# A change to a kernel

A Trainium2 kernel in raw Bass. Each change is traced through the code before it is run; then its result is given, and at the end why.

## The inputs

From the reference program:

~~~python
kernel_name = 'mk_cond_resid_d1_seqx_r2_0a40cd'
_drawn_inputs = setup_inputs
def setup_inputs(seed: int=0):
    np.random.seed(seed)
    _w = jnp.asarray
    def _rec_inputs():
        import jax
        import jax.numpy as jnp
        _rk = jax.random.key(seed)
        x = -0.000125 + 0.9999 * jax.random.normal(jax.random.fold_in(_rk, 1), (8, 512, 512), jnp.float32)
        _lenS = 512 - jax.random.randint(jax.random.fold_in(_rk, 7), (8,), 0, max(1, 512 // 4) + 1, jnp.int32)
        _lenS2 = 512 - jax.random.randint(jax.random.fold_in(_rk, 8), (8,), 0, max(1, 512 // 4) + 1, jnp.int32)
        cond_1024 = -0.00493535 + 1.00056 * jax.random.normal(jax.random.fold_in(_rk, 11), (8, 512), jnp.float32)
        return (x, cond_1024)
    x, cond_1024 = _rec_inputs()
    def _L0_cond_setup():
        import jax, jax.numpy as jnp
        import numpy as np
        INPUT_DIM = 512
        LATENT_DIM = 512
        key = jax.random.key(seed)
        ks = jax.random.split(key, 8)
        B, T = (64, 256)
        concat_dim = INPUT_DIM + LATENT_DIM
        s = lambda fan_in: 1.0 / np.sqrt(fan_in)
        return {'x': jax.random.normal(ks[0], (B, T, INPUT_DIM), dtype=jnp.float32), 'h0': jax.random.normal(ks[1], (B, LATENT_DIM), dtype=jnp.float32), 'w_W': jax.random.uniform(ks[2], (concat_dim, 2 * LATENT_DIM), jnp.float32, -s(concat_dim), s(concat_dim)), 'w_b': jax.random.uniform(ks[3], (2 * LATENT_DIM,), jnp.float32, -s(concat_dim), s(concat_dim)), 'wx_W': jax.random.uniform(ks[4], (INPUT_DIM, LATENT_DIM), jnp.float32, -s(INPUT_DIM), s(INPUT_DIM)), 'wx_b': jax.random.uniform(ks[5], (LATENT_DIM,), jnp.float32, -s(INPUT_DIM), s(INPUT_DIM)), 'wh_W': jax.random.uniform(ks[6], (LATENT_DIM, LATENT_DIM), jnp.float32, -s(LATENT_DIM), s(LATENT_DIM)), 'wh_b': jax.random.uniform(ks[7], (LATENT_DIM,), jnp.float32, -s(LATENT_DIM), s(LATENT_DIM))}
    _L0_cond_all = _L0_cond_setup()
    _L0_cond_in = {k: v for k, v in _L0_cond_all.items() if k in ('w_W', 'w_b', 'wx_W', 'wx_b', 'wh_W', 'wh_b')}
    del _L0_cond_all
    return {'x': x, 'cond_1024': cond_1024, 'L0_cond_w_W': _L0_cond_in['w_W'], 'L0_cond_w_b': _L0_cond_in['w_b'], 'L0_cond_wx_W': _L0_cond_in['wx_W'], 'L0_cond_wx_b': _L0_cond_in['wx_b'], 'L0_cond_wh_W': _L0_cond_in['wh_W'], 'L0_cond_wh_b': _L0_cond_in['wh_b']}
def setup_inputs(seed=0):
    import zlib
    import numpy as np
    out = dict(_drawn_inputs(seed))
    spreads = {}
    factors = {'L0_cond_w_b': 25.789, 'L0_cond_wx_b': 2.765, 'L0_cond_wh_b': 5.617}
    for name, (base, spread) in spreads.items():
        noise = np.random.default_rng([zlib.crc32(name.encode()), seed]).standard_normal(out[name].shape)
        drawn = base * np.exp(spread * noise) if base else spread * noise
        out[name] = jnp.asarray(drawn.astype(out[name].dtype))
    for name, factor in factors.items():
        out[name] = (out[name] * factor).astype(out[name].dtype)
    return out
~~~

## The kernel

This version passes the check below.

~~~python
import concourse.bass as bass
from concourse import mybir
from contextlib import ExitStack
F32 = mybir.dt.float32
BF16 = mybir.dt.bfloat16
ALU = mybir.AluOpType
ACT = mybir.ActivationFunctionType
AX = mybir.AxisListType
P = 128
Q = 32
def build(nc, x, h0, w_h, w_x, b_x, b_h, out):
    KC, T, B = x.shape[1], x.shape[2], x.shape[3]
    D = KC * P
    GATES = 3
    R, M, Z = range(GATES)
    N = GATES * D
    PARTS = 3
    STEPS = 16
    BLOCKS = T // STEPS
    TOK = STEPS * B
    UNITS = GATES * KC
    Y_HALF = STEPS // 2
    S = STEPS - 1
    TILES = P // Q
    GROUPS = ((R, M, Z),)
    GROUP_OF = {g: (n, group.index(g)) for n, group in enumerate(GROUPS) for g in group}
    x_list = [(u, k) for u in range(UNITS) for k in range(KC)]
    X_PER_STEP = len(x_list) // STEPS
    X_PLAN = [x_list[X_PER_STEP * s:X_PER_STEP * (s + 1)] for s in range(STEPS)]
    X_ENDS = [[u for u, k in plan if k == KC - 1] for plan in X_PLAN]
    PITCH = 2 * B + Q
    ctx = ExitStack()
    with ctx:
        def sb(name, shape, dt):
            return ctx.enter_context(nc.sbuf_tensor(name, shape, dt))
        def sem(name):
            return ctx.enter_context(nc.semaphore(name))
        x_sb = sb("x_sb", [P, KC, T * B], F32)
        wx = sb("wx", [P, KC, UNITS, P], F32)
        wh_rest = sb("wh_rest", [P, KC, N], F32)
        wh = sb("wh", [P, PARTS, KC, TILES, GATES, P], BF16)
        bias_x = sb("bias_x", [P, UNITS], F32)
        bias_h = sb("bias_h", [P, KC], F32)
        xg = sb("xg", [P, 2, STEPS, GATES, KC, B], F32)
        h = sb("h", [P, STEPS, KC, PARTS, B], F32)
        y = sb("y", [P, KC, STEPS, B], F32)
        terms = sb("terms", [P, GATES, KC, PITCH], F32)
        pre_r = sb("pre_r", [P, KC, B], F32)
        pre_z = sb("pre_z", [P, KC, B], F32)
        hm = sb("hm", [P, KC, B], F32)
        r_gate = sb("r_gate", [P, KC, B], F32)
        z_gate = sb("z_gate", [P, KC, B], F32)
        one_minus_z = sb("one_minus_z", [P, KC, B], F32)
        r_hm = sb("r_hm", [P, KC, B], F32)
        m_pre = sb("m_pre", [P, KC, B], F32)
        n_tanh = sb("n_tanh", [P, KC, B], F32)
        zn = sb("zn", [P, KC, B], F32)
        zh = sb("zh", [P, KC, B], F32)
        ps = ctx.enter_context(nc.psum_tensor("ps", [P, 8, 512], F32))
        X_BANK = 6
        h_flat = h[:, :, :, :, :].bitcast(BF16).rearrange("p s c a b -> p s c (a b)")
        def h_top(part, s):
            return h_flat[:, s, :, part * 2 * B + 1:(part + 1) * 2 * B:2]
        wh_flat = wh[:, :, :, :, :, :].rearrange("p a k j g n -> p a k (j g n)")
        def first_term(g):
            return B if g == M else 0
        def transposed(g):
            at = first_term(g) + B
            return terms[:, g, :, at:at + Q]
        def summed(g):
            at = first_term(g)
            return terms[:, g, :, at:at + (1 + PARTS) * B].rearrange("p c (s b) -> p c b s", b=B)
        def product_of(g):
            n, i = GROUP_OF[g]
            return ps[:, n, i * P:(i + 1) * P].rearrange("p (c q) -> p c q", q=Q)
        bias_loaded = sem("bias_loaded")
        h0_loaded = sem("h0_loaded")
        wh_loaded = [sem(f"wh_loaded{k}") for k in range(KC)]
        wx_loaded = sem("wx_loaded")
        x_loaded = sem("x_loaded")
        y_stored = sem("y_stored")
        first_cut = [sem(f"first_cut{k}") for k in range(KC)]
        next_cut = [sem(f"next_cut{k}") for k in range(KC)]
        rest_left = [sem(f"rest_left{k}") for k in range(KC)]
        start_rest = sem("start_rest")
        ps_cleared = sem("ps_cleared")
        group_done = [sem(f"group_done{n}") for n in range(len(GROUPS))]
        x_product = sem("x_product")
        turned = [sem(f"turned{g}") for g in range(GATES)]
        r_summed = sem("r_summed")
        z_summed = sem("z_summed")
        hm_ready = sem("hm_ready")
        r_ready = sem("r_ready")
        z_ready = sem("z_ready")
        r_hm_ready = sem("r_hm_ready")
        m_pre_ready = sem("m_pre_ready")
        tanh_ready = sem("tanh_ready")
        zh_ready = sem("zh_ready")
        zn_ready = sem("zn_ready")
        h_written = sem("h_written")
        rest1_written = sem("rest1_written")
        h_ready = sem("h_ready")
        x_placed = sem("x_placed")
        bh_placed = sem("bh_placed")
        xg_ready = sem("xg_ready")
        y_early = sem("y_early")
        y_late = sem("y_late")
        block = ctx.enter_context(nc.Block())
        def held(eng, value):
            return value if isinstance(value, int) else eng.snap(value)
        @block.sync
        def _(sp):
            sp.sem_inc(y_stored, 16)
            sp.dma_start(h[:, S, :, 0, :], h0).then_inc(h0_loaded, 16)
            sp.dma_start(bias_x[:, :], b_x).then_inc(bias_loaded, 16)
            sp.dma_start(bias_h[:, :], b_h).then_inc(bias_loaded, 16)
            x_flat = x.rearrange("p c t b -> p c (t b)")
            out_flat = out.rearrange("p c t b -> p c (t b)")
            def load_wh(k):
                sp.dma_start(wh_rest[:, k, :], w_h[:, k, :]).then_inc(wh_loaded[k], 16)
            for i in range(2):
                sp.dma_start(x_sb[:, :, i * TOK:(i + 1) * TOK], x_flat[:, :, i * TOK:(i + 1) * TOK])\
                    .then_inc(x_loaded, 16)
            for k in range(KC // 2):
                load_wh(k)
            for k in range(KC):
                sp.dma_start(wx[:, k, :, :], w_x[:, k, :, :]).then_inc(wx_loaded, 16)
            for k in range(KC // 2, KC):
                load_wh(k)
            with sp.Fori(2, BLOCKS) as i:
                sp.wait_ge(x_loaded, sp.snap(i * 16))
                cols = bass.ds(sp.snap(i * TOK), TOK)
                sp.dma_start(x_sb[:, :, cols], x_flat[:, :, cols]).then_inc(x_loaded, 16)
            sp.wait_ge(x_loaded, BLOCKS * 16)
            sp.sem_inc(x_loaded, 16)
            with sp.Fori(0, BLOCKS) as i:
                done = sp.snap(i + 2)
                sp.wait_ge(y_early, done)
                sp.wait_ge(y_late, done)
                sp.dma_start(out_flat[:, :, bass.ds(sp.snap(i * TOK), TOK)],
                             y[:, :, :, :].rearrange("p c t b -> p c (t b)")).then_inc(y_stored, 16)
            sp.wait_ge(y_stored, 16 * (BLOCKS + 1))
        @block.tensor
        def _(pe):
            def x_products(plan, i_next, unit0):
                for u, k in plan:
                    if k == 0 and not (isinstance(unit0, int) and unit0 + u < 2):
                        pe.wait_ge(xg_ready, unit0 + (u - 1))
                    cols = slice(0, TOK) if isinstance(i_next, int) else bass.ds(i_next * TOK, TOK)
                    mm = pe.matmul(ps[:, X_BANK + u % 2, 0:TOK], wx[:, k, u, :], x_sb[:, k, cols],
                                   start=(k == 0), stop=(k == KC - 1))
                    if k == KC - 1:
                        mm.then_inc(x_product, 1)
            def h_products(n, group, s):
                wide = len(group) * P
                for k in range(KC):
                    for part in range(PARTS):
                        for j in range(TILES):
                            at = (j * GATES + group[0]) * P
                            mm = pe.matmul(ps[Q * j:Q * j + PARTS * B, n, 0:wide],
                                           h_flat[:, s - 1 if s else S, k, 1::2],
                                           wh_flat[:, part, k, at:at + wide],
                                           start=(k == 0 and part == 0),
                                           stop=(k == KC - 1 and part == PARTS - 1),
                                           tile_position=(0, Q * j))
                mm.then_inc(group_done[n], 1)
            def step(t0, s):
                nxt = held(pe, t0 + (s + 1))
                pe.wait_ge(h_ready, nxt)
                for n, group in enumerate(GROUPS):
                    h_products(n, group, s)
            pe.wait_ge(x_loaded, 2 * 16)
            pe.wait_ge(wx_loaded, KC * 16)
            x_products(x_list, 0, 0)
            for k in range(KC):
                pe.wait_ge(first_cut[k], 1)
                pe.wait_ge(next_cut[k], PARTS - 1)
            pe.wait_ge(ps_cleared, 1)
            with nc.Fori(0, BLOCKS - 1, engines=(mybir.EngineType.PE,), hint_back_edge=True) as i:
                t0 = pe.snap(i * STEPS)
                nxt_block = pe.snap(i + 1)
                unit0 = pe.snap(i * UNITS + UNITS)
                pe.wait_ge(x_loaded, pe.snap(t0 + 3 * 16))
                for s in range(STEPS):
                    step(t0, s)
                    x_products(X_PLAN[s], nxt_block, unit0)
            for s in range(STEPS):
                step(STEPS * (BLOCKS - 1), s)
        @block.scalar
        def _(act):
            def empty(u, which, unit0):
                g, c = divmod(u, KC)
                act.wait_ge(bias_loaded, 2 * 16)
                act.wait_ge(x_product, unit0 + (u + 1))
                dst = xg[:, which, :, g, c, :].rearrange("p a t b -> p (a t) b")
                act.activation(dst, ps[:, X_BANK + u % 2, 0:TOK].rearrange("p (t b) -> p t b", b=B),
                               ACT.Identity, bias=bias_x[:, u:u + 1]).then_inc(xg_ready, 1)
            def step(t0, s, other, unit0, last):
                nxt = held(act, t0 + (s + 1))
                act.wait_ge(r_summed, nxt)
                act.activation(r_gate[:, :, :], pre_r[:, :, :], ACT.Sigmoid).then_inc(r_ready, 1)
                act.wait_ge(z_summed, nxt)
                act.activation(one_minus_z[:, :, :], pre_z[:, :, :], ACT.Sigmoid, scale=-1.0)
                act.activation(z_gate[:, :, :], pre_z[:, :, :], ACT.Sigmoid).then_inc(z_ready, 1)
                act.wait_ge(m_pre_ready, nxt)
                act.activation(n_tanh[:, :, :], m_pre[:, :, :], ACT.Tanh).then_inc(tanh_ready, 1)
                if not last:
                    for u in X_ENDS[s]:
                        empty(u, other, unit0)
            act.wait_ge(bias_loaded, 2 * 16)
            act.activation(n_tanh[:, :, 0], bias_h[:, :], ACT.Sigmoid)
            bh = bias_h[:, :].unsqueeze(2).to_broadcast([P, KC, B])
            act.activation(terms[:, M, :, B:2 * B], bh, ACT.Copy).then_inc(bh_placed, 1)
            def cut_part(part, k):
                act.wait_ge(rest_left[k], part)
                act.activation(wh[:, part, k].rearrange("p j g n -> p (j g n)"), wh_rest[:, k, :], ACT.Copy)\
                    .then_inc(next_cut[k], 1)
            for part, k in ((1, 0), (1, 1), (2, 0), (2, 1)):
                cut_part(part, k)
            cuts = {5: [(1, 2)], 8: [(1, 3), (2, 2)], 10: [(2, 3)]}
            for u in range(UNITS):
                empty(u, slice(0, 1), 0)
                for part, k in cuts.get(u, []):
                    cut_part(part, k)
            with nc.Fori(0, BLOCKS - 1, engines=(mybir.EngineType.Activation,), hint_back_edge=True) as i:
                t0 = act.snap(i * STEPS)
                other = bass.ds(act.snap((i + 1) % 2), 1)
                unit0 = act.snap(i * UNITS + UNITS)
                for s in range(STEPS):
                    step(t0, s, other, unit0, False)
            for s in range(STEPS):
                step(STEPS * (BLOCKS - 1), s, None, None, True)
        @block.vector
        def _(dve):
            def turn(g, nxt):
                dve.wait_ge(group_done[GROUP_OF[g][0]], nxt)
                dve.transpose(transposed(g), product_of(g)).then_inc(turned[g], 1)
            def sum_up(g, dst, done, nxt):
                dve.wait_ge(turned[g], nxt)
                dve.tensor_reduce(dst[:, :, :], summed(g), AX.X, ALU.add).then_inc(done, 1)
            def step(t0, i, s):
                nxt = held(dve, t0 + (s + 1))
                if s == 0:
                    dve.wait_ge(y_early, held(dve, i + 1))
                if s == Y_HALF:
                    dve.wait_ge(y_late, held(dve, i + 1))
                dve.wait_ge(x_placed, nxt)
                turn(R, nxt)
                sum_up(R, pre_r, r_summed, nxt)
                turn(M, nxt)
                sum_up(M, hm, hm_ready, nxt)
                turn(Z, nxt)
                dve.wait_ge(r_ready, nxt)
                dve.wait_ge(hm_ready, nxt)
                dve.tensor_tensor(r_hm[:, :, :], r_gate[:, :, :], hm[:, :, :], ALU.mult).then_inc(r_hm_ready, 1)
                sum_up(Z, pre_z, z_summed, nxt)
                dve.wait_ge(r_hm_ready, nxt)
                dve.tensor_tensor(m_pre[:, :, :], r_hm[:, :, :], terms[:, M, :, 0:B], ALU.add)\
                    .then_inc(m_pre_ready, 1)
                dve.wait_ge(tanh_ready, nxt)
                dve.tensor_tensor(zn[:, :, :], one_minus_z[:, :, :], n_tanh[:, :, :], ALU.mult).then_inc(zn_ready, 1)
                dve.wait_ge(zh_ready, nxt)
                dve.wait_ge(zn_ready, nxt)
                dve.tensor_tensor(h[:, s, :, 0, :], zn[:, :, :], zh[:, :, :], ALU.add).then_inc(h_written, 1)
                dve.wait_ge(h_written, nxt)
                dve.tensor_tensor(h[:, s, :, 1, :], h[:, s, :, 0, :], h_top(0, s), ALU.subtract)\
                    .then_inc(rest1_written, 1)
                dve.wait_ge(rest1_written, nxt)
                dve.tensor_tensor(h[:, s, :, 2, :], h[:, s, :, 1, :], h_top(1, s), ALU.subtract).then_inc(h_ready, 1)
            dve.memset(ps[:, 0:len(GROUPS), :], 0.0).then_inc(ps_cleared, 1)
            dve.wait_ge(h0_loaded, 16)
            dve.tensor_tensor(h[:, S, :, 1, :], h[:, S, :, 0, :], h_top(0, S), ALU.subtract).then_inc(start_rest, 1)
            dve.wait_ge(start_rest, 1)
            dve.tensor_tensor(h[:, S, :, 2, :], h[:, S, :, 1, :], h_top(1, S), ALU.subtract).then_inc(h_ready, 1)
            def take_off(part, k):
                dve.tensor_tensor(wh_rest[:, k, :], wh_rest[:, k, :], wh[:, part, k].rearrange("p j g n -> p (j g n)"),
                                  ALU.subtract).then_inc(rest_left[k], 1)
            for k in range(KC):
                dve.wait_ge(wh_loaded[k], 16)
                dve.tensor_copy(wh[:, 0, k].rearrange("p j g n -> p (j g n)"), wh_rest[:, k, :]).then_inc(first_cut[k], 1)
                dve.wait_ge(first_cut[k], 1)
                take_off(0, k)
                if k % 2:
                    for k1 in (k - 1, k):
                        dve.wait_ge(next_cut[k1], 1)
                        take_off(1, k1)
            dve.wait_ge(bh_placed, 1)
            with nc.Fori(0, BLOCKS - 1, engines=(mybir.EngineType.DVE,), hint_back_edge=True) as i:
                t0 = dve.snap(i * STEPS)
                for s in range(STEPS):
                    step(t0, i, s)
            for s in range(STEPS):
                step(STEPS * (BLOCKS - 1), BLOCKS - 1, s)
        @block.gpsimd
        def _(pool):
            def place_x(which, s):
                pool.tensor_copy(terms[:, :, :, 0:B],
                                 xg[:, which, s].rearrange("p a g c b -> p (a g) c b")).then_inc(x_placed, 1)
            def add_x(s0, base, early_or_late):
                cols = base + s0 * B
                xs = x_sb[:, :, cols:cols + Y_HALF * B] if isinstance(cols, int) else \
                    x_sb[:, :, bass.ds(cols, Y_HALF * B)]
                pool.tensor_tensor(y[:, :, s0:s0 + Y_HALF, :], xs.rearrange("p c (t b) -> p c t b", b=B),
                                   h[:, s0:s0 + Y_HALF, :, 0, :].rearrange("p t c b -> p c t b"), ALU.add)\
                    .then_inc(early_or_late, 1)
            def step(t0, s, this, other, unit0, last):
                nxt = held(pool, t0 + (s + 1))
                pool.wait_ge(z_ready, nxt)
                pool.tensor_tensor(zh[:, :, :], z_gate[:, :, :], h[:, s - 1 if s else S, :, 0, :], ALU.mult)\
                    .then_inc(zh_ready, 1)
                if s < S:
                    pool.wait_ge(m_pre_ready, nxt)
                    place_x(this, s + 1)
                elif not last:
                    pool.wait_ge(xg_ready, unit0 + UNITS)
                    pool.wait_ge(m_pre_ready, nxt)
                    place_x(other, 0)
                if s % Y_HALF == Y_HALF - 1:
                    if s == Y_HALF - 1:
                        pool.wait_ge(y_stored, held(pool, t0 + 16))
                    pool.wait_ge(x_loaded, 16)
                    pool.wait_ge(h_written, nxt)
                    add_x(s + 1 - Y_HALF, t0 * B, y_early if s < Y_HALF else y_late)
            pool.sem_inc(y_early, 1)
            pool.sem_inc(y_late, 1)
            pool.wait_ge(xg_ready, UNITS)
            place_x(slice(0, 1), 0)
            with nc.Fori(0, BLOCKS - 1, engines=(mybir.EngineType.Pool,), hint_back_edge=True) as i:
                t0 = pool.snap(i * STEPS)
                this = bass.ds(pool.snap(i % 2), 1)
                other = bass.ds(pool.snap((i + 1) % 2), 1)
                unit0 = pool.snap(i * UNITS + UNITS)
                for s in range(STEPS):
                    step(t0, s, this, other, unit0, False)
            final = slice((BLOCKS - 1) % 2, (BLOCKS - 1) % 2 + 1)
            for s in range(STEPS):
                step(STEPS * (BLOCKS - 1), s, final, None, None, True)
def kernel(x, cond_1024, L0_cond_w_W, L0_cond_w_b, L0_cond_wx_W, L0_cond_wx_b, L0_cond_wh_W, L0_cond_wh_b):
    import numpy as np
    import concourse.bacc as bacc
    from concourse.bass_utils import run_bass_kernel_spmd
    x, cond = np.asarray(x), np.asarray(cond_1024)
    w_W, wx_W, wh_W = np.asarray(L0_cond_w_W), np.asarray(L0_cond_wx_W), np.asarray(L0_cond_wh_W)
    w_b, wx_b, wh_b = np.asarray(L0_cond_w_b), np.asarray(L0_cond_wx_b), np.asarray(L0_cond_wh_b)
    B, T, D = x.shape
    KC = D // P
    J = P // Q
    def by_partition(a, axis):
        a = np.moveaxis(a, axis, 0)
        a = a.reshape(J, KC, Q, *a.shape[1:]).swapaxes(1, 2)
        return a.reshape(P, KC, *a.shape[3:])
    def gates(rz, m):
        return [rz[..., 0:D], m, rz[..., D:2 * D]]
    rows_h = by_partition(np.stack(gates(w_W[D:], wh_W), 1), 0)
    rows_x = by_partition(np.stack(gates(w_W[:D], wx_W), 1), 0)
    arrays = {
        "x": np.ascontiguousarray(by_partition(x, 2).transpose(0, 1, 3, 2)),
        "h0": np.ascontiguousarray(by_partition(cond, 1)),
        "w_h": np.ascontiguousarray(rows_h.reshape(P, KC, 3, J, P).transpose(0, 1, 3, 2, 4).reshape(P, KC, 3 * D)),
        "w_x": np.ascontiguousarray(rows_x.reshape(P, KC, 3, J, KC, Q).transpose(0, 1, 2, 4, 3, 5)
                                    .reshape(P, KC, 3 * KC, P)),
        "b_x": np.ascontiguousarray(by_partition(np.stack(gates(w_b, wx_b), 1), 0).transpose(0, 2, 1)
                                    .reshape(P, 3 * KC)),
        "b_h": np.ascontiguousarray(by_partition(wh_b, 0)),
    }
    nc = bacc.Bacc("TRN2", target_bir_lowering=False, num_devices=1)
    args = {n: nc.dram_tensor(f"in_{n}", a.shape, F32, kind="ExternalInput").ap() for n, a in arrays.items()}
    out = nc.dram_tensor("out_h", (P, KC, T, B), F32, kind="ExternalOutput").ap()
    build(nc, out=out, **args)
    r = run_bass_kernel_spmd(nc, [{f"in_{n}": a for n, a in arrays.items()}], core_ids=[0])
    got = r.results[0]["out_h"]
    got = got.reshape(J, Q, KC, T, B).transpose(4, 3, 0, 2, 1)
    return np.ascontiguousarray(got.reshape(B, T, D))
~~~

## The check

Each version is built for the chip and then run in the instruction-level simulator with its race detector on. The run must end, and the outputs must be finite and agree with the reference within bounds. A version can fail by a data race, a semaphore race, a deadlock, NaN or inf, wrong values, a read of memory that it has not written, or a refusal by the build. The simulator fills memory that was never written with NaN and refuses most reads of bytes that still belong to an earlier tile.

## Change 1, to the kernel above

~~~diff
--- before.py
+++ after.py
@@ -15,6 +15,9 @@
     R, M, Z = range(GATES)
     N = GATES * D
     PARTS = 3
+    HALVES = 2
+    HC = KC // HALVES
+    HB = HC * B
     STEPS = 16
     BLOCKS = T // STEPS
     TOK = STEPS * B
@@ -22,57 +25,61 @@
     Y_HALF = STEPS // 2
     S = STEPS - 1
     TILES = P // Q
-    GROUPS = ((R, M, Z),)
-    GROUP_OF = {g: (n, group.index(g)) for n, group in enumerate(GROUPS) for g in group}
+    RM = 2 * P
     x_list = [(u, k) for u in range(UNITS) for k in range(KC)]
     X_PER_STEP = len(x_list) // STEPS
     X_PLAN = [x_list[X_PER_STEP * s:X_PER_STEP * (s + 1)] for s in range(STEPS)]
     X_ENDS = [[u for u, k in plan if k == KC - 1] for plan in X_PLAN]
-    PITCH = 2 * B + Q
+    PITCH = B + Q
+    SLOTS = PARTS + 1
+    TRI = 3
+    REGION = HB * TRI
+    HALF = PARTS * REGION + 2
     ctx = ExitStack()
     with ctx:
         def sb(name, shape, dt):
             return ctx.enter_context(nc.sbuf_tensor(name, shape, dt))
         def sem(name):
             return ctx.enter_context(nc.semaphore(name))
+        def halves(name):
+            return [sem(f"{name}{o}") for o in range(HALVES)]
         x_sb = sb("x_sb", [P, KC, T * B], F32)
         wx = sb("wx", [P, KC, UNITS, P], F32)
         wh_rest = sb("wh_rest", [P, KC, N], F32)
-        wh = sb("wh", [P, PARTS, KC, TILES, GATES, P], BF16)
+        wh = sb("wh", [P, PARTS, KC, N], BF16)
         bias_x = sb("bias_x", [P, UNITS], F32)
         bias_h = sb("bias_h", [P, KC], F32)
         xg = sb("xg", [P, 2, STEPS, GATES, KC, B], F32)
-        h = sb("h", [P, STEPS, KC, PARTS, B], F32)
+        h_0 = sb("h_0", [P, KC, B], F32)
+        h = sb("h", [P, STEPS, HALVES, HALF], F32)
         y = sb("y", [P, KC, STEPS, B], F32)
-        terms = sb("terms", [P, GATES, KC, PITCH], F32)
         pre_r = sb("pre_r", [P, KC, B], F32)
-        pre_z = sb("pre_z", [P, KC, B], F32)
-        hm = sb("hm", [P, KC, B], F32)
-        r_gate = sb("r_gate", [P, KC, B], F32)
-        z_gate = sb("z_gate", [P, KC, B], F32)
-        one_minus_z = sb("one_minus_z", [P, KC, B], F32)
-        r_hm = sb("r_hm", [P, KC, B], F32)
-        m_pre = sb("m_pre", [P, KC, B], F32)
-        n_tanh = sb("n_tanh", [P, KC, B], F32)
-        zn = sb("zn", [P, KC, B], F32)
-        zh = sb("zh", [P, KC, B], F32)
+        pre_z = sb("pre_z", [P, HALVES, HC, B], F32)
+        m_by = sb("m_by", [P, HALVES, HB, 2], F32)
+        m_add = sb("m_add", [P, HALVES, HB, 2], F32)
+        m_pre = sb("m_pre", [P, HALVES, HB, 2], F32)
+        h_by = sb("h_by", [P, HALVES, HB, TRI], F32)
+        warm = sb("warm", [P, KC], F32)
         ps = ctx.enter_context(nc.psum_tensor("ps", [P, 8, 512], F32))
-        X_BANK = 6
-        h_flat = h[:, :, :, :, :].bitcast(BF16).rearrange("p s c a b -> p s c (a b)")
-        def h_top(part, s):
-            return h_flat[:, s, :, part * 2 * B + 1:(part + 1) * 2 * B:2]
-        wh_flat = wh[:, :, :, :, :, :].rearrange("p a k j g n -> p a k (j g n)")
-        def first_term(g):
-            return B if g == M else 0
-        def transposed(g):
-            at = first_term(g) + B
-            return terms[:, g, :, at:at + Q]
-        def summed(g):
-            at = first_term(g)
-            return terms[:, g, :, at:at + (1 + PARTS) * B].rearrange("p c (s b) -> p c b s", b=B)
-        def product_of(g):
-            n, i = GROUP_OF[g]
-            return ps[:, n, i * P:(i + 1) * P].rearrange("p (c q) -> p c q", q=Q)
+        RM_BANK, R_TERMS, M_TERMS, Z_BANK, X_BANK = 0, 1, 2, 3, 5
+        def terms(g):
+            return ps[:, R_TERMS + g, 0:KC * PITCH].rearrange("p (c w) -> p c w", w=PITCH)
+        def mid(part, s, o):
+            at = 1 + part * REGION
+            return h[:, s, o, at:at + REGION].rearrange("p (i w) -> p i w", w=TRI)[:, :, 1]
+        h_bf = h[:, :, :, :].bitcast(BF16)
+        def mid_top(part, s, o):
+            at = 2 * (1 + part * REGION)
+            return h_bf[:, s, o, at:at + 2 * REGION].rearrange("p (i w) -> p i w", w=2 * TRI)[:, :, 3]
+        def parts_of(s, k):
+            o, ci = divmod(k, HC)
+            at = 2 * (1 + TRI * ci + 1) + 1
+            step = 2 * TRI * HC
+            return h_bf[:, s, o, at:at + step * (PARTS * B - 1) + 1:step]
+        def by_chunk(a, slot):
+            return a[:, :, :, slot].rearrange("p o (b c) -> p o c b", c=HC)
+        def z_slots(o):
+            return ps[:, Z_BANK + o, 0:HC * SLOTS * B].rearrange("p (c s b) -> p c s b", c=HC, s=SLOTS)
         bias_loaded = sem("bias_loaded")
         h0_loaded = sem("h0_loaded")
         wh_loaded = [sem(f"wh_loaded{k}") for k in range(KC)]
@@ -82,27 +89,30 @@
         first_cut = [sem(f"first_cut{k}") for k in range(KC)]
         next_cut = [sem(f"next_cut{k}") for k in range(KC)]
         rest_left = [sem(f"rest_left{k}") for k in range(KC)]
-        start_rest = sem("start_rest")
+        start_h = sem("start_h")
         ps_cleared = sem("ps_cleared")
-        group_done = [sem(f"group_done{n}") for n in range(len(GROUPS))]
+        constants = sem("constants")
+        rm_done = sem("rm_done")
+        z_done = halves("z_done")
         x_product = sem("x_product")
-        turned = [sem(f"turned{g}") for g in range(GATES)]
+        r_turned = sem("r_turned")
+        m_turned = sem("m_turned")
         r_summed = sem("r_summed")
-        z_summed = sem("z_summed")
-        hm_ready = sem("hm_ready")
+        hm_summed = sem("hm_summed")
+        z_summed = halves("z_summed")
         r_ready = sem("r_ready")
-        z_ready = sem("z_ready")
-        r_hm_ready = sem("r_hm_ready")
-        m_pre_ready = sem("m_pre_ready")
-        tanh_ready = sem("tanh_ready")
-        zh_ready = sem("zh_ready")
-        zn_ready = sem("zn_ready")
-        h_written = sem("h_written")
-        rest1_written = sem("rest1_written")
-        h_ready = sem("h_ready")
-        x_placed = sem("x_placed")
+        z_ready = halves("z_ready")
+        m_pre_ready = halves("m_pre_ready")
+        tanh_ready = halves("tanh_ready")
+        h_written = halves("h_written")
+        rest1_written = halves("rest1_written")
+        h_ready = halves("h_ready")
+        xr_placed = sem("xr_placed")
+        xz_placed = sem("xz_placed")
+        xm_placed = sem("xm_placed")
         bh_placed = sem("bh_placed")
         xg_ready = sem("xg_ready")
+        xg_turned = sem("xg_turned")
         y_early = sem("y_early")
         y_late = sem("y_late")
         block = ctx.enter_context(nc.Block())
@@ -111,7 +121,7 @@
         @block.sync
         def _(sp):
             sp.sem_inc(y_stored, 16)
-            sp.dma_start(h[:, S, :, 0, :], h0).then_inc(h0_loaded, 16)
+            sp.dma_start(h_0[:, :, :], h0).then_inc(h0_loaded, 16)
             sp.dma_start(bias_x[:, :], b_x).then_inc(bias_loaded, 16)
             sp.dma_start(bias_h[:, :], b_h).then_inc(bias_loaded, 16)
             x_flat = x.rearrange("p c t b -> p c (t b)")
@@ -151,24 +161,38 @@
                                    start=(k == 0), stop=(k == KC - 1))
                     if k == KC - 1:
                         mm.then_inc(x_product, 1)
-            def h_products(n, group, s):
-                wide = len(group) * P
-                for k in range(KC):
+            def rm_products(ks, s):
+                for k in ks:
                     for part in range(PARTS):
                         for j in range(TILES):
-                            at = (j * GATES + group[0]) * P
-                            mm = pe.matmul(ps[Q * j:Q * j + PARTS * B, n, 0:wide],
-                                           h_flat[:, s - 1 if s else S, k, 1::2],
-                                           wh_flat[:, part, k, at:at + wide],
+                            mm = pe.matmul(ps[Q * j:Q * j + PARTS * B, RM_BANK, 0:RM],
+                                           parts_of(s - 1 if s else S, k),
+                                           wh[:, part, k, j * RM:(j + 1) * RM],
                                            start=(k == 0 and part == 0),
                                            stop=(k == KC - 1 and part == PARTS - 1),
                                            tile_position=(0, Q * j))
-                mm.then_inc(group_done[n], 1)
+                return mm
+            def z_products(o, s):
+                for ci in range(HC):
+                    col = 2 * D + (HC * o + ci) * P
+                    for k in range(KC):
+                        for part in range(PARTS):
+                            mm = pe.matmul(ps[:, Z_BANK + o, ci * SLOTS * B:(ci * SLOTS + PARTS) * B],
+                                           wh[:, part, k, col:col + P], parts_of(s - 1 if s else S, k),
+                                           start=(ci == 0 and k == 0 and part == 0),
+                                           stop=(ci == HC - 1 and k == KC - 1 and part == PARTS - 1),
+                                           skip_group_check=True)
+                return mm
             def step(t0, s):
                 nxt = held(pe, t0 + (s + 1))
-                pe.wait_ge(h_ready, nxt)
-                for n, group in enumerate(GROUPS):
-                    h_products(n, group, s)
+                pe.wait_ge(m_turned, nxt)
+                pe.wait_ge(h_ready[0], nxt)
+                rm_products(range(HC), s)
+                pe.wait_ge(h_ready[1], nxt)
+                rm_products(range(HC, KC), s).then_inc(rm_done, 1)
+                pe.wait_ge(xz_placed, nxt)
+                for o in range(HALVES):
+                    z_products(o, s).then_inc(z_done[o], 1)
             pe.wait_ge(x_loaded, 2 * 16)
             pe.wait_ge(wx_loaded, KC * 16)
             x_products(x_list, 0, 0)
@@ -195,26 +219,51 @@
                 dst = xg[:, which, :, g, c, :].rearrange("p a t b -> p (a t) b")
                 act.activation(dst, ps[:, X_BANK + u % 2, 0:TOK].rearrange("p (t b) -> p t b", b=B),
                                ACT.Identity, bias=bias_x[:, u:u + 1]).then_inc(xg_ready, 1)
-            def step(t0, s, other, unit0, last):
+            def place_xr(which, s):
+                act.activation(terms(R)[:, :, 0:B], xg[:, which, s, R].rearrange("p a c b -> p (a c) b"), ACT.Copy)\
+                    .then_inc(xr_placed, 1)
+            def place_xz(which, s):
+                dst = ps[:, Z_BANK:Z_BANK + HALVES, 0:HC * SLOTS * B] \
+                    .rearrange("p o (c s b) -> p o c s b", c=HC, s=SLOTS)[:, :, :, PARTS, :]
+                src = xg[:, which, s, Z].rearrange("p a (o c) b -> p (a o) c b", c=HC)
+                act.activation(dst, src, ACT.Copy).then_inc(xz_placed, 1)
+            def update(o, nxt):
+                act.wait_ge(z_summed[o], nxt)
+                act.activation(h_by[:, o, :, 2].rearrange("p (b c) -> p c b", c=HC), pre_z[:, o, :, :], ACT.Sigmoid)\
+                    .then_inc(z_ready[o], 1)
+            def new(o, s, nxt):
+                act.wait_ge(m_pre_ready[o], nxt)
+                n_twice = h[:, s - 1 if s else S, o, 1:1 + REGION].rearrange("p (i w) -> p i w", w=TRI)[:, :, 0::2]
+                act.activation(n_twice, m_pre[:, o, :, 1].unsqueeze(2).to_broadcast([P, HB, 2]), ACT.Tanh)\
+                    .then_inc(tanh_ready[o], 1)
+            def step(t0, s, this, other, unit0, last):
                 nxt = held(act, t0 + (s + 1))
                 act.wait_ge(r_summed, nxt)
-                act.activation(r_gate[:, :, :], pre_r[:, :, :], ACT.Sigmoid).then_inc(r_ready, 1)
-                act.wait_ge(z_summed, nxt)
-                act.activation(one_minus_z[:, :, :], pre_z[:, :, :], ACT.Sigmoid, scale=-1.0)
-                act.activation(z_gate[:, :, :], pre_z[:, :, :], ACT.Sigmoid).then_inc(z_ready, 1)
-                act.wait_ge(m_pre_ready, nxt)
-                act.activation(n_tanh[:, :, :], m_pre[:, :, :], ACT.Tanh).then_inc(tanh_ready, 1)
+                act.activation(by_chunk(m_by, 1), pre_r[:, :, :].rearrange("p (o c) b -> p o c b", c=HC), ACT.Sigmoid)\
+                    .then_inc(r_ready, 1)
+                update(0, nxt)
+                new(0, s, nxt)
+                update(1, nxt)
+                new(1, s, nxt)
                 if not last:
                     for u in X_ENDS[s]:
                         empty(u, other, unit0)
+                if s < S:
+                    place_xr(this, s + 1)
+                    place_xz(this, s + 1)
+                elif not last:
+                    act.wait_ge(xg_ready, unit0 + UNITS)
+                    act.sem_inc(xg_turned, 1)
+                    place_xr(other, 0)
+                    place_xz(other, 0)
             act.wait_ge(bias_loaded, 2 * 16)
-            act.activation(n_tanh[:, :, 0], bias_h[:, :], ACT.Sigmoid)
+            act.activation(warm[:, :], bias_h[:, :], ACT.Sigmoid)
+            act.wait_ge(ps_cleared, 1)
             bh = bias_h[:, :].unsqueeze(2).to_broadcast([P, KC, B])
-            act.activation(terms[:, M, :, B:2 * B], bh, ACT.Copy).then_inc(bh_placed, 1)
+            act.activation(terms(M)[:, :, 0:B], bh, ACT.Copy).then_inc(bh_placed, 1)
             def cut_part(part, k):
                 act.wait_ge(rest_left[k], part)
-                act.activation(wh[:, part, k].rearrange("p j g n -> p (j g n)"), wh_rest[:, k, :], ACT.Copy)\
-                    .then_inc(next_cut[k], 1)
+                act.activation(wh[:, part, k, :], wh_rest[:, k, :], ACT.Copy).then_inc(next_cut[k], 1)
             for part, k in ((1, 0), (1, 1), (2, 0), (2, 1)):
                 cut_part(part, k)
             cuts = {5: [(1, 2)], 8: [(1, 3), (2, 2)], 10: [(2, 3)]}
@@ -222,62 +271,101 @@
                 empty(u, slice(0, 1), 0)
                 for part, k in cuts.get(u, []):
                     cut_part(part, k)
+            act.wait_ge(xg_ready, UNITS)
+            place_xr(slice(0, 1), 0)
+            place_xz(slice(0, 1), 0)
             with nc.Fori(0, BLOCKS - 1, engines=(mybir.EngineType.Activation,), hint_back_edge=True) as i:
                 t0 = act.snap(i * STEPS)
+                this = bass.ds(act.snap(i % 2), 1)
                 other = bass.ds(act.snap((i + 1) % 2), 1)
                 unit0 = act.snap(i * UNITS + UNITS)
                 for s in range(STEPS):
-                    step(t0, s, other, unit0, False)
+                    step(t0, s, this, other, unit0, False)
+            final = slice((BLOCKS - 1) % 2, (BLOCKS - 1) % 2 + 1)
             for s in range(STEPS):
-                step(STEPS * (BLOCKS - 1), s, None, None, True)
+                step(STEPS * (BLOCKS - 1), s, final, None, None, True)
         @block.vector
         def _(dve):
-            def turn(g, nxt):
-                dve.wait_ge(group_done[GROUP_OF[g][0]], nxt)
-                dve.transpose(transposed(g), product_of(g)).then_inc(turned[g], 1)
-            def sum_up(g, dst, done, nxt):
-                dve.wait_ge(turned[g], nxt)
-                dve.tensor_reduce(dst[:, :, :], summed(g), AX.X, ALU.add).then_inc(done, 1)
+            def turn(g, done):
+                dve.transpose(terms(g)[:, :, B:B + Q],
+                              ps[:, RM_BANK, g * P:(g + 1) * P].rearrange("p (c q) -> p c q", q=Q)).then_inc(done, 1)
+            def summed(g):
+                return terms(g)[:, :, 0:(1 + PARTS) * B].rearrange("p c (s b) -> p c b s", b=B)
+            def sum_z(o, nxt):
+                dve.wait_ge(z_done[o], nxt)
+                dve.tensor_reduce(pre_z[:, o, :, :], z_slots(o).rearrange("p c s b -> p c b s"), AX.X, ALU.add)\
+                    .then_inc(z_summed[o], 1)
+            def mix_m(o):
+                dve.tensor_tensor_scan(m_pre[:, o].rearrange("p i w -> p (i w)"),
+                                       m_by[:, o].rearrange("p i w -> p (i w)"),
+                                       m_add[:, o].rearrange("p i w -> p (i w)"), 0.0, ALU.mult, ALU.add)\
+                    .then_inc(m_pre_ready[o], 1)
+            def mix_h(o, s, nxt):
+                dve.wait_ge(z_ready[o], nxt)
+                dve.wait_ge(tanh_ready[o], nxt)
+                dve.tensor_tensor_scan(h[:, s, o, 0:REGION], h_by[:, o].rearrange("p i w -> p (i w)"),
+                                       h[:, s - 1 if s else S, o, 1:1 + REGION], 0.0, ALU.mult, ALU.add)\
+                    .then_inc(h_written[o], 1)
+            def write_rest1(o, s, nxt):
+                dve.wait_ge(h_written[o], nxt)
+                dve.tensor_tensor(mid(1, s, o), mid(0, s, o), mid_top(0, s, o), ALU.subtract)\
+                    .then_inc(rest1_written[o], 1)
+            def write_rest2(o, s, nxt):
+                dve.wait_ge(rest1_written[o], nxt)
+                dve.tensor_tensor(mid(2, s, o), mid(1, s, o), mid_top(1, s, o), ALU.subtract).then_inc(h_ready[o], 1)
             def step(t0, i, s):
                 nxt = held(dve, t0 + (s + 1))
                 if s == 0:
                     dve.wait_ge(y_early, held(dve, i + 1))
                 if s == Y_HALF:
                     dve.wait_ge(y_late, held(dve, i + 1))
-                dve.wait_ge(x_placed, nxt)
-                turn(R, nxt)
-                sum_up(R, pre_r, r_summed, nxt)
-                turn(M, nxt)
-                sum_up(M, hm, hm_ready, nxt)
-                turn(Z, nxt)
+                dve.wait_ge(xr_placed, nxt)
+                dve.wait_ge(rm_done, nxt)
+                turn(R, r_turned)
+                turn(M, m_turned)
+                dve.wait_ge(r_turned, nxt)
+                dve.tensor_reduce(pre_r[:, :, :], summed(R), AX.X, ALU.add).then_inc(r_summed, 1)
+                dve.wait_ge(m_turned, held(dve, t0 + (s + 2)))
+                dve.tensor_reduce(by_chunk(m_add, 0), summed(M).rearrange("p (o c) b s -> p o c b s", c=HC),
+                                  AX.X, ALU.add).then_inc(hm_summed, 1)
+                sum_z(0, nxt)
+                dve.wait_ge(xm_placed, nxt)
+                dve.wait_ge(hm_summed, nxt)
                 dve.wait_ge(r_ready, nxt)
-                dve.wait_ge(hm_ready, nxt)
-                dve.tensor_tensor(r_hm[:, :, :], r_gate[:, :, :], hm[:, :, :], ALU.mult).then_inc(r_hm_ready, 1)
-                sum_up(Z, pre_z, z_summed, nxt)
-                dve.wait_ge(r_hm_ready, nxt)
-                dve.tensor_tensor(m_pre[:, :, :], r_hm[:, :, :], terms[:, M, :, 0:B], ALU.add)\
-                    .then_inc(m_pre_ready, 1)
-                dve.wait_ge(tanh_ready, nxt)
-                dve.tensor_tensor(zn[:, :, :], one_minus_z[:, :, :], n_tanh[:, :, :], ALU.mult).then_inc(zn_ready, 1)
-                dve.wait_ge(zh_ready, nxt)
-                dve.wait_ge(zn_ready, nxt)
-                dve.tensor_tensor(h[:, s, :, 0, :], zn[:, :, :], zh[:, :, :], ALU.add).then_inc(h_written, 1)
-                dve.wait_ge(h_written, nxt)
-                dve.tensor_tensor(h[:, s, :, 1, :], h[:, s, :, 0, :], h_top(0, s), ALU.subtract)\
-                    .then_inc(rest1_written, 1)
-                dve.wait_ge(rest1_written, nxt)
-                dve.tensor_tensor(h[:, s, :, 2, :], h[:, s, :, 1, :], h_top(1, s), ALU.subtract).then_inc(h_ready, 1)
-            dve.memset(ps[:, 0:len(GROUPS), :], 0.0).then_inc(ps_cleared, 1)
+                mix_m(0)
+                sum_z(1, nxt)
+                mix_m(1)
+                mix_h(0, s, nxt)
+                write_rest1(0, s, nxt)
+                write_rest2(0, s, nxt)
+                mix_h(1, s, nxt)
+                write_rest1(1, s, nxt)
+                write_rest2(1, s, nxt)
+            dve.memset(ps[:, RM_BANK:M_TERMS + 1, :], 0.0).then_inc(ps_cleared, 1)
+            dve.memset(h[:, :, :, :], 0.0).then_inc(start_h, 1)
+            dve.memset(m_by[:, :, :, :], 0.0).then_inc(constants, 1)
+            dve.memset(h_by[:, :, :, :], 0.0).then_inc(constants, 1)
+            dve.wait_ge(constants, 2)
+            dve.memset(h_by[:, :, :, 1], -1.0).then_inc(constants, 1)
+            dve.wait_ge(constants, 3)
+            dve.sem_inc(m_turned, 1)
             dve.wait_ge(h0_loaded, 16)
-            dve.tensor_tensor(h[:, S, :, 1, :], h[:, S, :, 0, :], h_top(0, S), ALU.subtract).then_inc(start_rest, 1)
-            dve.wait_ge(start_rest, 1)
-            dve.tensor_tensor(h[:, S, :, 2, :], h[:, S, :, 1, :], h_top(1, S), ALU.subtract).then_inc(h_ready, 1)
+            dve.wait_ge(start_h, 1)
+            for o in range(HALVES):
+                dve.tensor_copy(mid(0, S, o).rearrange("p (b c) -> p c b", c=HC),
+                                h_0[:, HC * o:HC * (o + 1), :]).then_inc(start_h, 1)
+            dve.wait_ge(start_h, 3)
+            for o in range(HALVES):
+                dve.tensor_tensor(mid(1, S, o), mid(0, S, o), mid_top(0, S, o), ALU.subtract).then_inc(start_h, 1)
+            dve.wait_ge(start_h, 5)
+            for o in range(HALVES):
+                dve.tensor_tensor(mid(2, S, o), mid(1, S, o), mid_top(1, S, o), ALU.subtract).then_inc(h_ready[o], 1)
             def take_off(part, k):
-                dve.tensor_tensor(wh_rest[:, k, :], wh_rest[:, k, :], wh[:, part, k].rearrange("p j g n -> p (j g n)"),
-                                  ALU.subtract).then_inc(rest_left[k], 1)
+                dve.tensor_tensor(wh_rest[:, k, :], wh_rest[:, k, :], wh[:, part, k, :], ALU.subtract)\
+                    .then_inc(rest_left[k], 1)
             for k in range(KC):
                 dve.wait_ge(wh_loaded[k], 16)
-                dve.tensor_copy(wh[:, 0, k].rearrange("p j g n -> p (j g n)"), wh_rest[:, k, :]).then_inc(first_cut[k], 1)
+                dve.tensor_copy(wh[:, 0, k, :], wh_rest[:, k, :]).then_inc(first_cut[k], 1)
                 dve.wait_ge(first_cut[k], 1)
                 take_off(0, k)
                 if k % 2:
@@ -293,38 +381,41 @@
                 step(STEPS * (BLOCKS - 1), BLOCKS - 1, s)
         @block.gpsimd
         def _(pool):
-            def place_x(which, s):
-                pool.tensor_copy(terms[:, :, :, 0:B],
-                                 xg[:, which, s].rearrange("p a g c b -> p (a g) c b")).then_inc(x_placed, 1)
+            def place_xm(which, s):
+                for o in range(HALVES):
+                    placed = pool.tensor_copy(m_add[:, o, :, 1].rearrange("p (b c) -> p c b", c=HC),
+                                              xg[:, which, s, M, HC * o:HC * (o + 1), :]
+                                              .rearrange("p a c b -> p (a c) b"))
+                placed.then_inc(xm_placed, 1)
             def add_x(s0, base, early_or_late):
                 cols = base + s0 * B
-                xs = x_sb[:, :, cols:cols + Y_HALF * B] if isinstance(cols, int) else \
-                    x_sb[:, :, bass.ds(cols, Y_HALF * B)]
-                pool.tensor_tensor(y[:, :, s0:s0 + Y_HALF, :], xs.rearrange("p c (t b) -> p c t b", b=B),
-                                   h[:, s0:s0 + Y_HALF, :, 0, :].rearrange("p t c b -> p c t b"), ALU.add)\
-                    .then_inc(early_or_late, 1)
+                for c in range(KC):
+                    o, ci = divmod(c, HC)
+                    xs = x_sb[:, c, cols:cols + Y_HALF * B] if isinstance(cols, int) else \
+                        x_sb[:, c, bass.ds(cols, Y_HALF * B)]
+                    at = 1 + TRI * ci + 1
+                    hs = h[:, s0:s0 + Y_HALF, o, at:at + TRI * HC * (B - 1) + 1:TRI * HC]
+                    last = pool.tensor_tensor(y[:, c, s0:s0 + Y_HALF, :], xs.rearrange("p (t b) -> p t b", b=B), hs, ALU.add)
+                last.then_inc(early_or_late, 1)
             def step(t0, s, this, other, unit0, last):
                 nxt = held(pool, t0 + (s + 1))
-                pool.wait_ge(z_ready, nxt)
-                pool.tensor_tensor(zh[:, :, :], z_gate[:, :, :], h[:, s - 1 if s else S, :, 0, :], ALU.mult)\
-                    .then_inc(zh_ready, 1)
-                if s < S:
-                    pool.wait_ge(m_pre_ready, nxt)
-                    place_x(this, s + 1)
-                elif not last:
+                if s == S and not last:
                     pool.wait_ge(xg_ready, unit0 + UNITS)
-                    pool.wait_ge(m_pre_ready, nxt)
-                    place_x(other, 0)
+                if s < S or not last:
+                    pool.wait_ge(m_pre_ready[0], nxt)
+                    pool.wait_ge(m_pre_ready[1], nxt)
+                    place_xm(this if s < S else other, (s + 1) % STEPS)
                 if s % Y_HALF == Y_HALF - 1:
                     if s == Y_HALF - 1:
                         pool.wait_ge(y_stored, held(pool, t0 + 16))
                     pool.wait_ge(x_loaded, 16)
-                    pool.wait_ge(h_written, nxt)
+                    pool.wait_ge(h_written[0], nxt)
+                    pool.wait_ge(h_written[1], nxt)
                     add_x(s + 1 - Y_HALF, t0 * B, y_early if s < Y_HALF else y_late)
             pool.sem_inc(y_early, 1)
             pool.sem_inc(y_late, 1)
             pool.wait_ge(xg_ready, UNITS)
-            place_x(slice(0, 1), 0)
+            place_xm(slice(0, 1), 0)
             with nc.Fori(0, BLOCKS - 1, engines=(mybir.EngineType.Pool,), hint_back_edge=True) as i:
                 t0 = pool.snap(i * STEPS)
                 this = bass.ds(pool.snap(i % 2), 1)
@@ -353,10 +444,12 @@
         return [rz[..., 0:D], m, rz[..., D:2 * D]]
     rows_h = by_partition(np.stack(gates(w_W[D:], wh_W), 1), 0)
     rows_x = by_partition(np.stack(gates(w_W[:D], wx_W), 1), 0)
+    rm_cols = rows_h[:, :, 0:2].reshape(P, KC, 2, J, P).swapaxes(2, 3).reshape(P, KC, 2 * D)
+    z_cols = rows_h[:, :, 2].reshape(P, KC, J, KC, Q).swapaxes(2, 3).reshape(P, KC, D)
     arrays = {
         "x": np.ascontiguousarray(by_partition(x, 2).transpose(0, 1, 3, 2)),
         "h0": np.ascontiguousarray(by_partition(cond, 1)),
-        "w_h": np.ascontiguousarray(rows_h.reshape(P, KC, 3, J, P).transpose(0, 1, 3, 2, 4).reshape(P, KC, 3 * D)),
+        "w_h": np.ascontiguousarray(np.concatenate([rm_cols, z_cols], 2)),
         "w_x": np.ascontiguousarray(rows_x.reshape(P, KC, 3, J, KC, Q).transpose(0, 1, 2, 4, 3, 5)
                                     .reshape(P, KC, 3 * KC, P)),
         "b_x": np.ascontiguousarray(by_partition(np.stack(gates(w_b, wx_b), 1), 0).transpose(0, 2, 1)
~~~

### Trace

1. Hunks, with KC=4, B=8, T=512, HC=2, HB=16, REGION=48, HALF=146, PITCH=40.
- Constants and buffers: `h` becomes triples [P,16,2,146] and `m_pre` is reshaped; new `h_0`, `m_by`, `m_add`, `h_by`, `warm`. `terms` moves to PSUM: RM bank 0, terms banks 1 and 2, Z banks 3 and 4, X banks 5 and 6.
- Semaphores split per half; new `xr/xz/xm_placed`, `rm_done`, `m_turned`, `xg_turned`.
- SP: h0 loads into `h_0`.
- PE: `rm_products` into bank 0; `z_products` into banks 3 and 4 with weights stationary.
- ACT: `place_xr` writes bank 1, `place_xz` banks 3 and 4; sigmoids into `m_by`, `h_by`; tanh into `h[s-1]`.
- DVE: PSUM-to-PSUM transposes, reduces, two scans, new prologue.
- Pool: `zh` product and its `z_ready` wait removed; `place_xm`; per-chunk `add_x`.
- Host: `w_h` columns reordered.

2. Legality and bounds. Pool touches only `m_add`, `xg`, `x_sb`, `h`, `y`, all SBUF. PSUM writes by ACT and DVE are fp32; each DVE instruction has at most one PSUM input. `parts_of` for ci=1: at=11, step 12, last index 11+276=287 < 292. One part is 96 bf16 = 8 steps, so column n is part n//8, batch n%8. `mid(2)` ends at 145 < 146. SBUF growth: `h` goes from 6144 to 18688 bytes; with `x_sb` 65536, `wx` 24576, `wh_rest` 24576, `wh` 36864, `xg` 12288 the total is near 187 KB, under about 208 KiB.

3. Z accumulation. `start` is set only at ci=0, k=0, part=0. ci=0 writes columns 0:24, ci=1 columns 32:56; `place_xz` writes slot 3, columns 24:32 and 56:64. The Trainium skill, "PSUM — Partial Sum Buffer", states that the first matmul clears the bits of the whole bank and not the data, so ci=1 overwrites on its first matmul, and the ACT columns survive. All 64 columns read by `sum_z` have a writer.

4. Bank ordering.
- Bank 0: PE step t waits `m_turned>=t+1`; one seed increment plus one per step means turn(M) of step t-1 is complete. DVE waits `rm_done`. Bank 0 partitions 24..31 of each quadrant come from the memset.
- Bank 1: `place_xr` for t+1 follows ACT's `r_summed>=t+1`; DVE's turn(R) waits `xr_placed`.
- Bank 2: bias placed after `ps_cleared`; DVE waits `bh_placed`. Turn(M) of t+1 follows the `hm_summed` wait of t.
- Banks 3, 4: `place_xz` follows both `z_summed` waits; PE waits `xz_placed>=t+1`; DVE waits `z_done[o]`.

5. Scan values. `mix_m`: state = m_by*state + m_add over pairs: 0*state+hm, then r*hm+xm. `mix_h` over triples, multipliers (0,-1,z), addends (n, h_prev, n): n, then h_prev-n, then z(h_prev-n)+n = z·h_prev+(1-z)·n. Output starts at 0 and `mid` at 1, so the third element 3i+2 is `mid(0)` index 1+3i+1. Tanh writes positions 1+3i and 3+3i of `h[s-1]`, up to 48, never a mid position. Value path matches the old formula.

6. Is the tanh write into `h[s-1]` ordered against its other readers? PE reads bf16 halves of mids only, and `m_pre_ready` descends from `rm_done`, `z_summed[o]` from `z_done[o]`. For o=0, `z_products(1)` may still read `parts_of` half 0 while tanh writes half 0; the bytes are disjoint (mid against slots 0 and 2), though interleaved. Pool's `add_x` at s=7 reads mids of h[0:8] while tanh of step 8 writes h[7] non-mids: disjoint too. These close on exact bytes.

7. Ring overwrite of `h[s]`: the write at step t follows PE reads of step t-15 through many waits; `y_early`/`y_late` guard Pool's reads. Tanh at s=0 writes h[15] non-mids while Pool reads mids of h[8:16]: disjoint.

8. Gate buffers. ACT rewrites `m_by` at t+1 after `r_summed>=t+2`, which descends from `rm_done`, `h_ready[1]`, `h_written[1]`, `tanh_ready[1]`, `m_pre_ready[1]`. `h_by` and `pre_z` lie on the same chain. `m_add` slot 1: Pool waits both `m_pre_ready`, DVE waits `xm_placed`. That increment rides the second copy only, as does `add_x`'s on the fourth; each core writes its own partitions in FIFO order, and the old ACT code had a similar pair, but the order itself is what covers it: the Trainium skill, "PSUM — Partial Sum Buffer", lists these queues as strict FIFO.

9. `xg` double buffer, fill side. ACT reads `xg[other]` after `act.wait_ge(xg_ready, unit0 + UNITS)`; Pool has the same wait. For i=0 this is 24 = 12 prologue + 12. Closed.

10. `xg` reuse side. In block i, `empty` overwrites `xg[(i+1)%2]`, which block i-1 read. X_PER_STEP=3; X_ENDS: s=0 none, s=1 u=0 (R,c0), s=2 u=1, s=3 u=2, s=5 u=3, s=6 u=4 (first M). Pool's last read of that buffer is `place_xm(this, 15)` at s=14 of block i-1, which DVE waits on at s=15, long before ACT's writes. ACT's own last reads, `place_xr/xz(this,15)`, are waited on by DVE and PE, and reach ACT again through `r_summed`. `xg_turned` is incremented and never waited on; 31 increments, harmless.

11. X banks against counts: the unchanged wait `xg_ready >= unit0+u-1` keeps two units in flight over banks 5 and 6. Can it deadlock? PE at step s issues x products after z products; a k=0 wait needs the `empty` of unit u-2, finished at least a step earlier, and ACT's `empty` at step s waits on `x_product` of step s. PE reaches those without needing `xz_placed` of s+1. Example s=2: (1,2),(1,3),(2,0); unit 2 needs unit 0, emptied at s=1. No cycle.

12. Prologue counts. `start_h`: memset 1, copies 3, subtracts 5; waits 1, 3, 5 each need all increments. `constants` 2 then 3. `sem_inc(m_turned)` is a sequencer increment issued after the wait on `constants`; DVE later waits `>=t+2`, met by seed plus turns. Bank 0's clearing is guarded by `ps_cleared` on PE. `h_ready[o]`=1 after the prologue, t+2 after step t; PE waits t+1. `m_add` slot 0 is written by the M reduce, slot 1 by the prologue `place_xm`.

13. Junk values: scan position 3i holds n, 3i+1 holds h-n, finite; index 48 and the part regions start from the memset of `h`. Multiplier 0 times a finite state gives no NaN.

14. Host layout. `rm_cols` orders (j, g, col), matching `j*RM` and `g*P`. `z_cols` orders (c, j, q), so output partition j*32+q for chunk c, matching `by_partition`.

15. Weighing. No certain fault was found. The riskiest accesses are the tanh write interleaved with PE and Pool reads of `h`, disjoint by bytes, and ACT's writes into the Z banks, closed by `pe.wait_ge(xz_placed, nxt)` and the `z_summed` waits. Residual risk lies in builder rules on scans and 5-dimension reduces, where the Trainium skill does not say. The version is expected to pass.

Verdict before the run: it passes the check (chance of passing: 66 in 100).

### Result

The version passed the check. It also gave the right result on a Trainium2 chip.

## Why change 1 passed

A near version failed with a data race:

~~~text
PsumBankConflict: PSUM bank conflict (core 0): DVE WRITE(ps) and the earlier Activation WRITE(ps) both use PSUM bank 1, partitions 0-31, and nothing orders them: the earlier instruction is Activation instruction #23 and engine DVE is only synchronized with Activation instructions through #21.
Prior Instruction I-3589 : ACT Activation wait:S[xg_ready]>=12 out=[dt.float32@ps_set+512:[[4096, 128], [40, 4], [1, 8]]] in=[dt.float32@xg_set:[[3072, 128], [1, 32]], 0, 1, 0] func=ActivationFunctionType.Copy  update:S[xr_placed]++1
[cut]
~~~

From that version to this one:

~~~diff
--- before.py
+++ after.py
@@ -113,4 +113,5 @@
         bh_placed = sem("bh_placed")
         xg_ready = sem("xg_ready")
+        xg_turned = sem("xg_turned")
         y_early = sem("y_early")
         y_late = sem("y_late")
@@ -253,4 +254,5 @@
                 elif not last:
                     act.wait_ge(xg_ready, unit0 + UNITS)
+                    act.sem_inc(xg_turned, 1)
                     place_xr(other, 0)
                     place_xz(other, 0)
@@ -318,8 +320,8 @@
                 if s == Y_HALF:
                     dve.wait_ge(y_late, held(dve, i + 1))
+                dve.wait_ge(xr_placed, nxt)
                 dve.wait_ge(rm_done, nxt)
                 turn(R, r_turned)
                 turn(M, m_turned)
-                dve.wait_ge(xr_placed, nxt)
                 dve.wait_ge(r_turned, nxt)
                 dve.tensor_reduce(pre_r[:, :, :], summed(R), AX.X, ALU.add).then_inc(r_summed, 1)
~~~

The change moves `terms` into PSUM, so ScalarE and VectorE write the same bank every step. In bank 1, `place_xr` writes columns `0:B` of each 40-wide chunk and `turn(R, r_turned)` writes `B:B + Q`. The bytes are disjoint. The Trainium skill, "PSUM — Partial Sum Buffer", states that two engines on one bank and quadrant collide even at different addresses, and the message applies the same rule.

The line that holds it is `dve.wait_ge(xr_placed, nxt)` standing before `turn(R, r_turned)`. The near version had it after both turns, which guarded only the reduce's read.

I-3589 is the prologue `place_xr`: wait `xg_ready>=12`, offset 512, pitch 40, 8 columns. It follows `warm`, the bias copy, 8 `cut_part` and 12 `empty`, 22 in all, so it is #23. Instruction #21 is `cut_part(2, 3)`, which likely reaches DVE through `next_cut` and `rm_done`. The DVE write is likely `turn(R, r_turned)` of step 0, since ACT's `ps_cleared` wait orders the memset earlier.

The reverse order is closed by `act.wait_ge(r_summed, nxt)`, because that reduce follows `r_turned`. Banks 3 and 4 are closed by `pe.wait_ge(xz_placed, nxt)` and the `z_summed` waits. In the earlier kernel `terms` lay in SBUF. The near version on a chip: not run.

The trace in hindsight. Step 4 decided it: "DVE's turn(R) waits `xr_placed`" is the line the near version lacked at that place. Step 4 did not state that the two writes collide by bank despite disjoint columns, and step 15 ranked the tanh write and the Z banks above bank 1. Step 8 rested on an inference: it took strict FIFO queues as covering a Pool increment carried only by the last copy, while the cited page states queue order, not completion. The passing run settles step 15's doubt about the builder accepting the scans and the five-dimension reduce, and step 6's byte-disjoint accesses to `h` raised no race.

To carry over. When a change moves a buffer from SBUF into PSUM and two engines write different columns of it, check that the wait on the other engine's write stands before the first access to that bank, not only before the read that consumes those columns.
